# Epilogue reworked: residual sum moved to TensorE and PSUM, ELU reformulated on ScalarE, divide, ELU and measure steps interleaved on VectorE

A Trainium2 kernel in raw Bass, reviewed for correctness before it was run.

## The reference

~~~python
import numpy as np
import jax
import jax.numpy as jnp
def _softmax(x, axis=-1):
    return jax.nn.softmax(x, axis=axis)
def _gelu(x):
    return jax.nn.gelu(x, approximate=True)
def _silu(x):
    return jax.nn.silu(x)
def _sigmoid(x):
    return jax.nn.sigmoid(x)
def _layernorm(x, axis=-1, eps=1e-05):
    m = jnp.mean(x, axis=axis, keepdims=True)
    v = jnp.var(x, axis=axis, keepdims=True)
    return (x - m) / jnp.sqrt(v + eps)
def _scatter_add(tgt, idx, src, axis=0):
    return tgt.at[idx].add(src)
def _segment_sum(src, seg, n):
    return jax.ops.segment_sum(src, seg, n)
kernel_name = 'mk_gnn_resnorm_d1_gnn_r8_8cd8c2'
def setup_inputs(seed: int=0):
    np.random.seed(seed)
    _w = jnp.asarray
    def _rec_inputs():
        import jax
        import jax.numpy as jnp
        _gk = jax.random.key(seed)
        x = -0.000202 + 1 * jax.random.normal(jax.random.fold_in(_gk, 1), (6250, 128), jnp.float32)
        _s = jax.random.randint(jax.random.fold_in(_gk, 2), (100000,), 0, 6250, jnp.int32)
        _d = jax.random.randint(jax.random.fold_in(_gk, 3), (100000,), 0, 6250, jnp.int32)
        _loop = jnp.arange(6250, dtype=jnp.int32)
        src = jnp.concatenate([_s, _d, _loop])
        dst = jnp.concatenate([_d, _s, _loop])
        _o = jnp.argsort(dst, stable=True)
        src = src[_o]
        dst = dst[_o]
        edge_attr_128 = -6.47781e-05 + 0.999943 * jax.random.normal(jax.random.fold_in(_gk, 11), (206250, 128), jnp.float32)
        return (x, src, dst, edge_attr_128)
    x, src, dst, edge_attr_128 = _rec_inputs()
    def _L0_gnn_setup():
        import jax, jax.numpy as jnp
        import numpy as np
        N_NODES = 6250
        N_EDGES = 200000
        F = 128
        UNITS = 128
        def leaky_relu2(x):
            return jnp.where(x > 0, x, 0.2 * x)
        def glorot(key, shape):
            lim = np.sqrt(6.0 / (shape[0] + shape[1]))
            return jax.random.uniform(key, shape, jnp.float32, -lim, lim)
        key = jax.random.key(seed)
        ks = jax.random.split(key, 8)
        node = jax.random.normal(ks[0], (N_NODES, F), jnp.float32)
        edge = jax.random.normal(ks[1], (N_EDGES, F), jnp.float32)
        edge_index = jax.random.randint(ks[2], (N_EDGES, 2), 0, N_NODES, jnp.int64)
        W_lin = glorot(ks[3], (F, UNITS))
        b_lin = jnp.zeros((UNITS,), jnp.float32)
        W_att = glorot(ks[4], (2 * F, UNITS))
        b_att = jnp.zeros((UNITS,), jnp.float32)
        w_alpha = glorot(ks[5], (UNITS, 1))
        return {'node': node, 'edge': edge, 'edge_index': edge_index, 'W_lin': W_lin, 'b_lin': b_lin, 'W_att': W_att, 'b_att': b_att, 'w_alpha': w_alpha}
    _L0_gnn_all = _L0_gnn_setup()
    _L0_gnn_in = {k: v for k, v in _L0_gnn_all.items() if k in ('W_lin', 'b_lin', 'W_att', 'b_att', 'w_alpha')}
    del _L0_gnn_all
    return {'x': x, 'src': src, 'dst': dst, 'edge_attr_128': edge_attr_128, 'L0_gnn_W_lin': _L0_gnn_in['W_lin'], 'L0_gnn_b_lin': _L0_gnn_in['b_lin'], 'L0_gnn_W_att': _L0_gnn_in['W_att'], 'L0_gnn_b_att': _L0_gnn_in['b_att'], 'L0_gnn_w_alpha': _L0_gnn_in['w_alpha']}
def reference(x, src, dst, edge_attr_128, L0_gnn_W_lin, L0_gnn_b_lin, L0_gnn_W_att, L0_gnn_b_att, L0_gnn_w_alpha):
    import jax
    import jax.numpy as jnp
    def _L0_gnn_ref(node, edge, edge_index, W_lin, b_lin, W_att, b_att, w_alpha):
        import jax, jax.numpy as jnp
        import numpy as np
        N_NODES = 6250
        N_EDGES = 200000
        F = 128
        UNITS = 128
        def leaky_relu2(x):
            return jnp.where(x > 0, x, 0.2 * x)
        def glorot(key, shape):
            lim = np.sqrt(6.0 / (shape[0] + shape[1]))
            return jax.random.uniform(key, shape, jnp.float32, -lim, lim)
        recv = edge_index[:, 0]
        send = edge_index[:, 1]
        n_in = node[recv]
        n_out = node[send]
        wn_out = n_out @ W_lin + b_lin
        e_ij = leaky_relu2(jnp.concatenate([n_in, n_out], axis=-1) @ W_att + b_att)
        a_ij = (e_ij @ w_alpha)[:, 0]
        seg_max = jax.ops.segment_max(a_ij, recv, num_segments=N_NODES)
        seg_max = jnp.where(jnp.isfinite(seg_max), seg_max, 0.0)
        a_exp = jnp.exp(a_ij - seg_max[recv])
        denom = jax.ops.segment_sum(a_exp, recv, num_segments=N_NODES)
        alpha = a_exp / jnp.maximum(denom[recv], 1e-12)
        n_i = jax.ops.segment_sum(alpha[:, None] * wn_out, recv, num_segments=N_NODES)
        return jax.nn.elu(n_i)
    edge_index_t = jnp.stack([src, dst], axis=1)
    x = _layernorm(x + _L0_gnn_ref(x, edge_attr_128, edge_index_t, L0_gnn_W_lin, L0_gnn_b_lin, L0_gnn_W_att, L0_gnn_b_att, L0_gnn_w_alpha), axis=-1)
    return x
_drawn_inputs = setup_inputs
def setup_inputs(seed=0):
    import zlib
    import numpy as np
    out = dict(_drawn_inputs(seed))
    spreads = {'L0_gnn_b_lin': (0.0, 0.1), 'L0_gnn_b_att': (0.0, 0.8)}
    factors = {}
    for name, (base, spread) in spreads.items():
        noise = np.random.default_rng([zlib.crc32(name.encode()), seed]).standard_normal(out[name].shape)
        drawn = base * np.exp(spread * noise) if base else spread * noise
        out[name] = jnp.asarray(drawn.astype(out[name].dtype))
    for name, factor in factors.items():
        out[name] = (out[name] * factor).astype(out[name].dtype)
    return out
~~~

## The kernel before

This version passed the check below.

Parts that the change does not touch are left out, as marked.

~~~python
from contextlib import ExitStack
import concourse.bass as bass
from concourse import mybir
F32 = mybir.dt.float32
BF16 = mybir.dt.bfloat16
I32 = mybir.dt.int32
U8 = mybir.dt.uint8
ALU = mybir.AluOpType
ACT = mybir.ActivationFunctionType
AX_X = mybir.AxisListType.X
P = 128
BIG = float(2.0 ** 100)
LOW = float(2.0 ** 90)
EPS = 1e-5
SLOPE = 0.2
def gnn_kernel(nc, x, src, dst, w_lin, b_lin, w_att, b_att, w_alpha, out):
    N, F = x.shape
    E = src.shape[0]
    NB = -(-N // P)
    TAIL = N - (NB - 1) * P
    C = 4
    CHUNK = C * P
    PER = 4
    UNIT = P
    U = 8
    R = 2 * F
    PLACE = R + 1
    W = 512
    PIECE = W // 2
    LOCAL = W.bit_length() - 1
    PHASES = LOCAL + P.bit_length() - 1
    UNIT_BITS = UNIT.bit_length() - 1
    PAD_PLACES = NB * (UNIT - 1)
    PROWS = -(-PAD_PLACES // W)
    PC = PROWS * W // P
    PAD_ROW = NB * P
    SENDER_BITS = 13
    BLOCK_BITS = SENDER_BITS + UNIT_BITS
    MARK = 1 << 30
    OPEN = 3
    SETS = OPEN + 1
    WINDOWS = W * P // UNIT
    HALVES = 2
    LEFT = HALVES * (NB - 1)
    KEPT = WINDOWS - LEFT
    NO = KEPT // PER
    LEFT_ROWS = LEFT * UNIT // W
    FULL_ROWS = P - LEFT_ROWS
    FROM = [0] + [W * P + n * FULL_ROWS * W for n in range(OPEN)]
    E_L = E - FROM[OPEN]
    ROWS_L, REST_L = E_L // W, E_L % W
    LEFT_AT = [None] + [FULL_ROWS] * (OPEN - 1) + [ROWS_L + 1]
    PADS_FROM = LEFT_AT[OPEN] + LEFT_ROWS
    NL = -(-((E_L + LEFT * UNIT + PAD_PLACES) // UNIT) // PER)
    NCHS = [NO] * OPEN + [NL]
    BEGIN = [NO * s for s in range(SETS)]
    NCH = sum(NCHS)
    EACH_LEFT = LEFT * UNIT // P
# ... lines 59 to 78 left out
    PAD_AT = ends_in[0]
    SORTED = [(starts_in[runs_of(s) - 1] + stages_of(s, runs_of(s) - 1)) % 2 for s in range(SETS)]
    PREPARING = 3
    COUNTING = 11
    PADDING = 10
    GAP = 1
    LANE_RING = 4
    ROWS_EACH = 8
    ROW_CHUNKS = 13
    ROWS_TO = [UNIT * n // ROW_CHUNKS for n in range(ROW_CHUNKS + 1)]
    RING_S = 2
    COUNTS_S = 4
# ... lines 91 to 99 left out
    SORT_FROM, SORTED_AT = [None, 1], [None]
# ... lines 101 to 117 left out
    EMPTY_AT = SORTED_AT[OPEN - 1] + 3
    PADS_AT = SORT_FROM[OPEN] + PREPARING + COUNTING + LOCAL * (LOCAL - 1) // 4 + PADDING - 1
    TOTALS_AT = SORT_FROM[OPEN] + PREPARING + COUNTING + 1
    RAW_AT, LAST_AT, COUNT_AT = 12, 20, 23
# ... lines 122 to 124 left out
    GROUPS = PER
    GROUP = KEPT // GROUPS
    boundary_at = {BEGIN[s + 1] - 3: s for s in range(OPEN)}
    group_at = {BEGIN[s] + NO // GROUPS * (g + 1) + 1: (s, g) for s in range(OPEN) for g in range(GROUPS - 1)}
    X_LESS_AT = 100
# ... lines 130 to 149 left out
    QUADS = -(-NB // 4)
    PAIRS = -(-NB // 2)
    TABLE_BEFORE = [0, 1, 2, 3, 4, 5, 6, 7, 8]
    TABLE_BEHIND = {1: [9, 10], 3: [11, 12], 5: [13, 14], 6: [15], 7: [16, 17], 8: [18, 19], 9: [20, 21], 10: [22, 23]}
    TABLE_LAST = [24]
    table = nc.dram_tensor("qv_table", [(NB + 1) * P, R], F32, kind="Internal").ap()
    BYTES = R * 4
    table_bytes = table.bitcast(U8).rearrange("n r -> (n r)")
    pads_dram = nc.dram_tensor("pads", [P, PC], F32, kind="Internal").ap()
    sorted_dram = [nc.dram_tensor(f"windows{s}", [WINDOWS, UNIT], F32, kind="Internal").ap() for s in range(OPEN)]
    lanes_dram = [nc.dram_tensor(f"lane_list{s}", [P * W], BF16, kind="Internal").ap() for s in range(SETS)]
    with ExitStack() as ctx:
        def sb(name, shape, dt):
            return ctx.enter_context(nc.sbuf_tensor(name, shape, dt))
        def psum(name, shape, dt):
            return ctx.enter_context(nc.psum_tensor(name, shape, dt))
        def sem(name):
            return ctx.enter_context(nc.semaphore(name))
# ... lines 168 to 258 left out
        shrink = sb("shrink", [P, 4, PER], F32)
        spare = sb("spare", [P, 4 * CHUNK], F32)
        recip = sb("recip", [P, NB], F32)
        offset = sb("offset", [P, NB], F32)
        weightsT = spare[:, 0:2 * CHUNK].rearrange("p (s e) -> p s e", s=2)
        weights = spare[:, 2 * CHUNK:4 * CHUNK].rearrange("p (s e) -> p s e", s=2)
        stats = spare[:, 0:6 * NB].rearrange("p (b s) -> p b s", s=6)
        moments = spare[:, 6 * NB:8 * NB].rearrange("p (b s) -> p b s", s=2)
        early = rows[:].rearrange("p u c r -> p (u c r)")
        qv_out = early[:, 0:4 * R].rearrange("p (s n r) -> p s n r", s=2, r=R)
        xT = early[:, 4 * R:4 * R + 8 * P].rearrange("p (s c) -> p s c", s=2)
        elu_work = early[:, 0:NB * F].rearrange("p (b f) -> p b f", f=F)
        turned_ps = psum("turned_ps", [P, 4 * CHUNK], F32)
        aside = turned_ps[:, 0:CHUNK]
        weights_ps = turned_ps[:, CHUNK:2 * CHUNK]
        unit_sums_ps = turned_ps[:, 2 * CHUNK:4 * CHUNK].rearrange("p (i c) -> p i c", i=PER)[:, :, 0:F + 1]
        hidden_ps = psum("hidden_ps", [P, 2, CHUNK], F32)
        masked_ps = psum("masked_ps", [P, 2, CHUNK], F32)
        pair_ps = [hidden_ps[:], turned_ps[:, 2 * CHUNK:4 * CHUNK].rearrange("p (n c) -> p n c", n=2)]
        chosen = leaky[:].rearrange("p r e -> p (r e)").bitcast(BF16).rearrange("p (c n) -> p c n", c=PER)
        sender_ints = sloped[:, 0, :].bitcast(I32)
        sender_parts = sloped[:, 1, :].bitcast(BF16).rearrange("p (h n) -> p h n", h=2)
        rows_i = rows_of[:].bitcast(I32)
        kept_i = kept[:].bitcast(I32)
        onehotT_b = onehotT[:].bitcast(BF16).rearrange("p r (e h) -> p r e h", h=2)[:, :, :, 1]
        columns_i = columns[:].bitcast(I32)
        senders_of = senders[:].rearrange("q s (c n) -> q s n c", n=P)
        fresh_at = fresh[:].rearrange("p (u t) -> p u t", t=2)
        new_peaks_at = peaks[:, 2:].rearrange("p (u t) -> p u t", t=2)
        lows_at = lows[:].rearrange("p (u t) -> p u t", t=2)
        filled = sem("filled")
        emptied = sem("emptied")
        consts = sem("consts")
        consts_v = sem("consts_v")
        edges_in = [sem(f"edges_in{s}") for s in range(SETS)]
        x_in = sem("x_in")
        weights_in = sem("weights_in")
# ... lines 296 to 353 left out
        hidden_done = sem("hidden_done")
        sloped_ready = sem("sloped_ready")
        leaky_ready = sem("leaky_ready")
        masked_done = sem("masked_done")
        unit_low_ready = sem("unit_low_ready")
        new_low_ready = sem("new_low_ready")
        growth_ready = sem("growth_ready")
        weightsT_ready = sem("weightsT_ready")
        weights_done = sem("weights_done")
        weights_ready = sem("weights_ready")
        shrink_ready = sem("shrink_ready")
        low_sums_done = sem("low_sums_done")
        high_sums_done = sem("high_sums_done")
        sums_ready = sem("sums_ready")
        x_less = sem("x_less")
        finish = sem("finish")
        sqrt_done = sem("sqrt_done")
        divided = sem("divided")
        exp_done = sem("exp_done")
        mixed = sem("mixed")
        measured = sem("measured")
        spread = sem("spread")
        normed_a = sem("normed_a")
        normed_v = sem("normed_v")
        stored = sem("stored")
        SLICES = 7
        BY = NB // SLICES
        LEAD = 2
        FILLS = 9
        X_STEP = 4
        assert SLICES * BY == NB
        BATCHES = [(0, 3), (3, 5), (5, 6), (6, 7)]
        LAST_V = 4
        assert BATCHES[-1][1] * BY == NB
        def blocks_of(engine, k, times=1):
            word = nc.values_load_multi_w_load_instructions(
                packed[:, k:k + 1],
                engines=(engine,), min_val=0, max_val=(1 << 30) - 1,
                skip_runtime_bounds_check_because="they are four numbers of blocks of eight bits, each below 64")[1][0]
            turn = times.bit_length() - 1
            return [nc.s_assert_within((word & 63) * times if turn > 8 * n else word >> 8 * n - turn & 63 * times,
                                       0, (NB - 1) * times,
                                       skip_runtime_bounds_check_because="they are numbers of blocks, below NB")
                    for n in range(PER)]
        def rows_at_unit(k, c):
            if c == C - 1 and k in single_no:
                return single_rows[:, single_no[k] % RING_S, :]
            return rows[:, k % U, c, :]
        def fetched_in(n):
            return fetched[n % COUNTS_S], (n // COUNTS_S + 1) * UNIT * 16
        def place(k):
            s = min(k // NO, OPEN)
            return s, k - BEGIN[s]
        block = ctx.enter_context(nc.Block())
        @block.sync
        def _(sp):
            def load_edges(s):
                whole = FULL_ROWS if 0 < s < OPEN else P if s == 0 else ROWS_L
                for side, a in enumerate((src, dst)):
                    sp.dma_start(keys_i[0:whole, side, :],
                                 a[FROM[s]:FROM[s] + whole * W].rearrange("(p c) -> p c", c=W)).then_inc(edges_in[s], 16)
                    if s == OPEN:
                        sp.dma_start(keys_i[ROWS_L:ROWS_L + 1, side, 0:REST_L],
                                     a[E - REST_L:E].rearrange("(p c) -> p c", p=1)).then_inc(edges_in[s], 16)
            load_edges(0)
            sp.wait_ge(filled, 2)
            sp.dma_start(x_sb[:, 0:NB - 1, :],
                         x[0:(NB - 1) * P, :].rearrange("(b p) f -> p b f", p=P)).then_inc(x_in, 16)
            sp.dma_start(x_sb[0:TAIL, NB - 1, :], x[(NB - 1) * P:N, :]).then_inc(x_in, 16)
            for g in range(PAIRS):
                n = min(2, NB - 2 * g)
                sp.wait_ge(qv_ready, g + 1)
# ... lines 426 to 429 left out
            def read_kept(s):
                sp.wait_ge(scattered, 64 * (s + 1))
                sp.dma_start(kept[0:NO, :], sorted_dram[s][0:KEPT, :].rearrange("(n c) e -> n (c e)", c=PER)).then_inc(kept_in[s], 16)
                sp.dma_start(firsts[0:GROUP, 0, :].bitcast(F32),
                             sorted_dram[s][0:KEPT, 0:1].rearrange("(g m) e -> m (g e)", m=GROUP), allow_slow_non_contiguous=True).then_inc(firsts_in[s], 16)
                following = sorted_dram[s][1:KEPT + 1, 0:1].rearrange("(g m) e -> m (g e)", m=GROUP)
                sp.dma_start(firsts[0:GROUP - 1, 1, :].bitcast(F32), following[0:GROUP - 1, :],
                             allow_slow_non_contiguous=True).then_inc(firsts_in[s], 16)
                sp.dma_start(firsts[GROUP - 1:GROUP, 1, 0:GROUPS - 1].bitcast(F32),
                             following[GROUP - 1:GROUP, 0:GROUPS - 1], allow_slow_non_contiguous=True).then_inc(firsts_in[s], 16)
            def store_lanes(s):
                sp.wait_ge(lanes_ready, s + 1)
# ... lines 442 to 589 left out
        def _(act):
# ... lines 591 to 653 left out
            def stage_p(k):
                s, n = place(k)
                if n == 0:
                    act.wait_ge(blk_packed, 4 * (s + 1))
                of = blocks_of(mybir.EngineType.Activation, k, F)
                if k >= 2:
                    act.wait_ge(hidden_done, k - 1)
                for c in range(C):
                    last = a.activation(p_unit[:, k % 2, c * F:(c + 1) * F], p_all[:, bass.ds(of[c], F)], ACT.Copy)
                last.then_inc(p_staged, 1)
            def slope(k):
                act.wait_ge(hidden_done, k + 1)
                if k >= 2:
                    act.wait_ge(leaky_ready, k - 1)
                a.activation(sloped[:, k % 2, :], hidden_ps[:, k % 2, :], ACT.Copy, scale=SLOPE).then_inc(sloped_ready, 1)
            def weigh(k):
                if k >= 2:
                    act.wait_ge(weights_done, k - 1)
                act.wait_ge(new_low_ready, k + 1)
                at = place(k)[1] * 2 * PER + 2
                for n in range(PER):
                    unit = slice(n * UNIT, (n + 1) * UNIT)
                    last = a.activation(weightsT[:, k % 2, unit], masked_ps[:, k % 2, unit], ACT.Exp,
                                        bias=peaks[:, at + 2 * n:at + 2 * n + 1])
                last.then_inc(weightsT_ready, 1)
            def lessen(k):
                act.wait_ge(growth_ready, k + 1)
                if k >= 4:
                    act.wait_ge(sums_ready, (k - 3) * PER)
                a.activation(shrink[:, k % 4, :], growth[:, k % 4, :], ACT.Exp, scale=-1.0).then_inc(shrink_ready, 1)
            def copy_weights(k):
                act.wait_ge(weights_done, k + 1)
                if k >= 2:
                    act.wait_ge(high_sums_done, k - 1)
                a.activation(weights[:, k % 2, :], weights_ps, ACT.Copy).then_inc(weights_ready, 1)
            act.wait_ge(p_ready, PAIRS)
            for k in range(2):
                stage_p(k)
# ... lines 692 to 711 left out
            def besides(k):
                if k in turn_at:
                    s, run = turn_at[k]
                    act.wait_ge(aside_ps, aside_no["turn", (s, run)])
                    piece_out(s, run, aside, keys[:, 1 - ends_in[run], :]).then_inc(aside_out, 1)
                if k in rows_at:
# ... lines 718 to 730 left out
                    aside_copy(("old", s), lows_at[:, 0:NCHS[s + 1] * PER, 0], aside[:, 0:NCHS[s + 1] * PER])
                if COUNT_AT <= k < COUNT_AT + NB:
                    b = k - COUNT_AT
                    act.wait_ge(signed, b + 1)
                    act.wait_ge(raw_ready, 3)
                    a.activation(counting[:], last_blocks[:], ACT.Sign, bias=thresholds[:, b + 1:b + 2],
                                 accum_out=signs[:, b + 1:b + 2]).then_inc(signed, 1)
                b = (k - X_LESS_AT) * X_STEP
                if 0 <= b < NB:
                    at = slice(b, min(b + X_STEP, NB))
                    a.activation(x_sb[:, at, :], x_sb[:, at, :], ACT.Copy, bias=-1.0).then_inc(x_less, 1)
            def group_out(s, g):
                aside_copy(("group", (s, g)), peaks_T[0:GROUP, g, :], aside[0:GROUP, 0:P])
            for k in range(NCH):
                step(k)
            for g in range(SLICES):
                at = slice(g * BY, (g + 1) * BY)
                act.wait_ge(divided, g + 1)
                a.activation(elu_work[:, at, :], sums[:, at, 0:F], ACT.Exp).then_inc(exp_done, 1)
            for n, (first, end) in enumerate(BATCHES):
                at = slice(first * BY, end * BY)
                act.wait_ge(spread, 3 * n + 1)
                a.activation(recip[:, at], recip[:, at], ACT.Sqrt).then_inc(sqrt_done, 1)
                act.wait_ge(spread, 3 * n + 3)
                for b in range(first * BY, min(end * BY, NB - LAST_V)):
                    a.activation(x_sb[:, b, :], x_sb[:, b, :], ACT.Identity, scale=recip[:, b:b + 1],
                                 bias=offset[:, b:b + 1]).then_inc(normed_a, 1)
        @block.tensor
        def _(pe):
            t = nc.tensor
            pe.wait_ge(consts, 6)
            pe.wait_ge(filled, FILLS)
            pe.wait_ge(weights_in, 11 * 16)
            pe.wait_ge(bias_split, 7)
            pe.wait_ge(x_in, 32)
            def turn_x(q):
                if q >= 2:
                    pe.wait_ge(xT_ready, q - 1)
                for n in range(min(4, NB - 4 * q)):
                    mm = t.transpose(masked_ps[:, q % 2, n * P:(n + 1) * P], x_sb[:, 4 * q + n, :], identf[:])
                mm.then_inc(xT_ps, 1)
            def project(g):
                pe.wait_ge(xT_ready, g // 2 + 1)
                if g >= 2:
                    pe.wait_ge(p_ready, g - 1)
                    pe.wait_ge(qv_ready, g - 1)
                for n in range(min(2, NB - 2 * g)):
# ... lines 778 to 780 left out
                    mm = t.matmul(whole, onesb[:], bias_parts[:], start=False, stop=True, skip_group_check=True)
                mm.then_inc(pqv_ps, 1)
            def table_pair(g):
                if g % 2 == 0 and g // 2 + 1 < QUADS:
# ... lines 785 to 791 left out
            for run in range(runs_of(0) - 1):
                for h in (0, 1):
# ... lines 794 to 796 left out
                    for at in range(0, PIECE, P):
                        mm = t.transpose(turned_ps[:, h * CHUNK + at:h * CHUNK + at + P],
                                         keys[:, ends_in[run], h * PIECE + at:h * PIECE + at + P], identf[:])
                    mm.then_inc(turned, 1)
                for g in TABLE_BEHIND.get(run, []):
                    table_pair(g)
            def aside_free(name):
                pe.wait_ge(aside_out, aside_no[name] - 1)
            def turn_rows(s):
# ... lines 806 to 809 left out
                for c in range(C):
                    mm = t.transpose(aside[:, c * P:(c + 1) * P], keys[:, SORTED[s], c * P:(c + 1) * P], identf[:])
                mm.then_inc(aside_ps, 1)
                if s == 0:
                    for c in range(C):
                        mm = t.transpose(weights_ps[:, c * P:(c + 1) * P], keys[:, SORTED[s], c * P:(c + 1) * P], identf[:])
                    mm.then_inc(turned, 1)
            def spread_ranks(s):
                pe.wait_ge(windowed, 7 * s + 7)
                aside_free(("order", s))
                t.matmul(aside, onesf[:], ranks[:], start=True, stop=True).then_inc(aside_ps, 1)
            def turn_kept(s):
                pe.wait_ge(kept_in[s], 16)
                aside_free(("cols", s))
                for c in range(C):
                    mm = t.transpose(aside[:, c * P:c * P + NO], kept[0:NO, c * P:(c + 1) * P], identf[0:NO, 0:NO])
                mm.then_inc(aside_ps, 1)
            def choose_senders():
                pe.wait_ge(aside_out, aside_no["rows", 0])
                pe.wait_ge(parts_made, 5)
                for c in range(PER):
                    pe.wait_ge(chosen_ready, c + 1)
                    for h in (0, 1):
                        mm = t.matmul(weights_ps[:, 0:KEPT], sender_parts[:, h, c * UNIT:(c + 1) * UNIT], chosen[:, c, 0:KEPT],
                                      start=(c == 0 and h == 0), stop=(c == PER - 1 and h == 1))
                mm.then_inc(chosen_ps, 1)
            turn_rows(0)
            spread_ranks(0)
# ... lines 838 to 841 left out
            def hidden(k):
# ... lines 843 to 850 left out
                for c in range(C):
# ... lines 852 to 854 left out
                    mm = t.matmul(whole[:, unit], p_unit[:, k % 2, unit], onehotT[:, k % 4, unit],
                                  start=False, stop=True, skip_group_check=True)
                mm.then_inc(hidden_done, 1)
            def mask(k):
                pe.wait_ge(leaky_ready, k + 1)
# ... lines 860 to 862 left out
                t.matmul(whole, other[:], onehotT_b[:, k % 4, :], start=True, stop=False)
                t.matmul(whole, w_cols[:], leaky[:, k % 2, :], start=False, stop=True).then_inc(masked_done, 1)
            def turn_weights(k):
                pe.wait_ge(weightsT_ready, k + 1)
                if k >= 1:
                    pe.wait_ge(weights_ready, k)
                for c in range(C):
                    mm = t.transpose(weights_ps[:, c * P:(c + 1) * P], weightsT[:, k % 2, c * P:(c + 1) * P], identf[:])
                mm.then_inc(weights_done, 1)
            def unit_sums(k, first, end, done):
                pe.wait_ge(weights_ready, k + 1)
                if k >= 1:
                    pe.wait_ge(sums_ready, (k - 1) * PER + end)
                for c in range(first, end):
                    mm = t.matmul(unit_sums_ps[:, c, :], weights[:, k % 2, c * P:(c + 1) * P],
                                  rows_at_unit(k, c)[:, F:PLACE], start=True, stop=True)
                mm.then_inc(done, 1)
            def low_sums(k):
                unit_sums(k, 0, PER // 2, low_sums_done)
# ... lines 882 to 905 left out
            def besides(k):
                if k in turn_at:
# ... lines 908 to 912 left out
                    for c in range(C):
                        mm = t.transpose(aside[:, c * P:(c + 1) * P], keys[:, ends_in[run], c * P:(c + 1) * P], identf[:])
                    mm.then_inc(aside_ps, 1)
                if k in rows_at:
                    turn_rows(rows_at[k])
# ... lines 918 to 921 left out
                if k == TOTALS_AT:
                    pe.wait_ge(counted, 2 + 2 * 10 + 1)
                    aside_free(("totals", OPEN))
                    t.matmul(aside[:, 0:NB + 1], onesf[:], all_signs[:], start=True, stop=True).then_inc(aside_ps, 1)
                if k in absent_at:
                    s = absent_at[k]
                    pe.wait_ge(lasts_ready, s + 1)
                    aside_free(("absent", s))
                    for g in range(GROUPS):
                        mm = t.matmul(aside[0:NB, 0:1], last_of[0:GROUP, g, :], onesf[0:GROUP, 0:1],
                                      start=(g == 0), stop=(g == GROUPS - 1))
                    mm.then_inc(aside_ps, 1)
                if k in group_at:
                    turn_peaks(*group_at[k])
                if k in boundary_at:
                    s = boundary_at[k]
                    turn_peaks(s, GROUPS - 1)
                    pe.wait_ge(carry_ready, s + 1)
                    aside_free(("lows", s))
                    for g in range(GROUPS):
                        t.matmul(aside[0:NB, 0:P], last_of[0:GROUP, g, :], peaks_T[0:GROUP, g, :], start=(g == 0), stop=False)
                    t.matmul(aside[0:NB, 0:P], carry[:], lows_T[:], start=False, stop=True).then_inc(aside_ps, 1)
                    pe.wait_ge(unit_block_ready, s + 1)
                    aside_free(("old", s))
                    units = NCHS[s + 1] * PER
                    t.matmul(aside[:, 0:units], lows_T[:], unit_block[:, 0:units], start=True, stop=True).then_inc(aside_ps, 1)
            def turn_peaks(s, g):
                pe.wait_ge(new_low_ready, BEGIN[s] + NO // GROUPS * (g + 1))
                aside_free(("group", (s, g)))
                t.transpose(aside[0:GROUP, 0:P], new_peaks_at[:, g * GROUP:(g + 1) * GROUP, 0], identf[:]).then_inc(aside_ps, 1)
            for k in range(NCH):
                step(k)
        @block.vector
        def _(dve):
            v = nc.vector
            v.memset(bias_f[:], 0.0).then_inc(filled, 1)
            v.memset(x_sb[:, NB - 1, :], 0.0).then_inc(filled, 1)
            v.memset(identf[:], 0.0).then_inc(filled, 1)
            v.memset(other[:], -BIG).then_inc(filled, 1)
            v.memset(onesf[:], 1.0).then_inc(filled, 1)
            v.memset(onesb[:], 1.0).then_inc(filled, 1)
            v.memset(pad_rows[:], 0.0).then_inc(filled, 1)
            v.memset(single_rows[:, :, R:PLACE], 1.0).then_inc(filled, 1)
            v.memset(peaks[:, 0:1], 0.5 * BIG).then_inc(filled, 1)
            dve.wait_ge(consts, 4)
            v.tensor_copy(part_f[:], part_i[:]).then_inc(consts_v, 1)
            v.tensor_copy(window_no[:], window_i[:]).then_inc(consts_v, 1)
            v.tensor_scalar(thresholds[:], block_i[:], -1.0, 0.5, ALU.mult, ALU.add).then_inc(consts_v, 1)
            v.tensor_scalar(bit_i[:], part_i[:], 1, None, ALU.bitwise_and).then_inc(consts_v, 1)
            v.tensor_copy(block_f[:], block_i[:]).then_inc(consts_v, 1)
            v.memset(signs[:, 0:1], float(W)).then_inc(signed, 1)
            dve.wait_ge(consts_v, 4)
            v.tensor_scalar(row_sign[:], bit_i[:], -2.0, 1.0, ALU.mult, ALU.add).then_inc(consts_v, 1)
            v.tensor_scalar(pad_row_bit[:], pad_i[:], LOCAL, 1, ALU.arith_shift_right, ALU.bitwise_and).then_inc(pad_steps, 1)
            v.tensor_scalar(pad_col[:], pad_i[:], W - 1, None, ALU.bitwise_and).then_inc(pad_steps, 1)
            dve.wait_ge(pad_steps, 2)
            v.tensor_scalar(pad_up[:], pad_col[:], -2.0, float(W - 1), ALU.mult, ALU.add).then_inc(pad_steps, 1)
            v.tensor_scalar(pad_turn[:], pad_row_bit[:], -1.0, 1.0, ALU.mult, ALU.add).then_inc(pad_steps, 1)
            v.tensor_scalar(pad_sign[:], pad_row_bit[:], 2.0, -1.0, ALU.mult, ALU.add).then_inc(pad_steps, 1)
            dve.wait_ge(pad_steps, 5)
            v.tensor_tensor(pad_up[:], pad_up[:], pad_turn[:], ALU.mult).then_inc(pad_steps, 1)
            dve.wait_ge(pad_steps, 6)
            v.tensor_tensor(pad_up[:], pad_up[:], pad_i[:], ALU.add).then_inc(pad_steps, 1)
            dve.wait_ge(pad_steps, 7)
            v.tensor_copy(pad_col[:], pad_up[:]).then_inc(pad_steps, 1)
# ... lines 987 to 993 left out
            def pack_keys(s, packing):
                first, second = keys_i[packing, 0, :], keys_i[packing, 1, :]
                v.tensor_scalar(first, first, SENDER_BITS, MARK, ALU.logical_shift_left, ALU.bitwise_or).then_inc(prepared[s], 1)
                dve.wait_ge(prepared[s], 1)
                v.tensor_tensor(first, first, second, ALU.bitwise_or).then_inc(prepared[s], 1)
            def sign_rows(s):
                dve.wait_ge(prepared[s], 2)
                v.tensor_scalar(keys[:, 0, :], keys[:, 0, :], row_sign[:], None, ALU.mult).then_inc(prepared[s], 1)
            def make_pad_rows():
# ... lines 1003 to 1005 left out
                dve.wait_ge(pad_rows_ready, 1)
                v.tensor_scalar(pad_rows[:, 0:F], pad_rows[:, 0:F], LOW, None, ALU.add).then_inc(pad_rows_ready, 2)
                v.tensor_scalar(w_cols[:], onesf[:], w_col[:], None, ALU.mult).then_inc(w_cols_ready, 1)
            def compare(src, dst, dist):
# ... lines 1010 to 1018 left out
            def find_windows(s):
                n = 7 * s
                dve.wait_ge(aside_ps if s == 0 else aside_out, aside_no["rows", s])
                windows = (aside if s == 0 else rows_of[:]).rearrange("p (c e) -> p c e", c=PER)
                v.tensor_reduce(limits[:, 0, :], windows, AX_X, ALU.max).then_inc(windowed, 1)
                v.tensor_reduce(limits[:, 1, :], windows, AX_X, ALU.min).then_inc(windowed, 1)
                dve.wait_ge(windowed, n + 2)
                v.tensor_scalar(limit_blocks[:], limits[:].bitcast(I32), BLOCK_BITS, 63, ALU.arith_shift_right,
# ... lines 1027 to 1030 left out
                v.scalar_tensor_tensor(out=rank_block[:], in0=mixed_up[:], scalar=64.0, in1=limit_blocks[:, 0, :],
                                       op0=ALU.mult, op1=ALU.max).then_inc(windowed, 1)
                dve.wait_ge(windowed, n + 5)
                v.scalar_tensor_tensor(out=rank[:], in0=rank_block[:], scalar=float(WINDOWS), in1=window_no[:],
                                       op0=ALU.mult, op1=ALU.add).then_inc(windowed, 1)
                dve.wait_ge(windowed, n + 6)
                v.tensor_tensor(ranks[:].rearrange("p (c n) -> p c n", c=PER), identf[:].unsqueeze(1).to_broadcast([P, PER, P]),
                                rank[:].unsqueeze(2).to_broadcast([P, PER, P]), ALU.mult).then_inc(windowed, 1)
            def find_places(s, half):
# ... lines 1040 to 1042 left out
                for c in (0, 1) if half == 0 else (2, 3):
                    last = v.tensor_scalar(lower[:, c % 2, :], aside, rank[:, c:c + 1], None, ALU.is_lt, ALU.add,
                                           accum_out=place_f[:, c:c + 1])
                    last.then_inc(aside_out if c == PER - 1 else ranked, 1)
                if half:
                    dve.wait_ge(ranked, 3 * (s + 1))
# ... lines 1049 to 1361 left out
            def leaky_relu(k):
# ... lines 1363 to 1365 left out
                v.tensor_tensor(leaky[:, k % 2, :], hidden_ps[:, k % 2, :], sloped[:, k % 2, :],
                                ALU.max).then_inc(leaky_ready, 1)
            def lowest(k):
                dve.wait_ge(masked_done, k + 1)
                n = place(k)[1]
                v.tensor_reduce(lows_at[:, n * PER:(n + 1) * PER, 1], masked_ps[:, k % 2, :].rearrange("p (i e) -> p i e", i=PER), AX_X,
                                ALU.max, negate=True).then_inc(unit_low_ready, 1)
            def new_peaks(k):
                s, n = place(k)
# ... lines 1375 to 1383 left out
                v.tensor_tensor_scan(peaks[:, at + 1:at + 1 + 2 * PER], fresh[:, k * (2 * PER):(k + 1) * (2 * PER)],
                                     lows[:, at:at + 2 * PER], first, ALU.max, ALU.min).then_inc(new_low_ready, 1)
            def grow(k):
                dve.wait_ge(new_low_ready, k + 1)
# ... lines 1388 to 1392 left out
            def add_sums(k, i, of):
# ... lines 1394 to 1401 left out
                v.scalar_tensor_tensor(out=at, in0=at, scalar=shrink[:, k % 4, i:i + 1], in1=unit_sums_ps[:, i, :],
                                       op0=ALU.mult, op1=ALU.add).then_inc(sums_ready, 1)
            make_onehot(0)
            for k in range(4):
# ... lines 1406 to 1450 left out
                    new_peaks(k + 2)
                add_sums(k, 1, of)
                if k + 3 < NCH:
                    leaky_relu(k + 3)
                besides(k)
                add_sums(k, 2, of)
                if k + 2 < NCH:
                    grow(k + 2)
                if k + 5 < NCH:
                    make_onehot(k + 5)
                add_sums(k, 3, of)
            for k in range(NCH):
                step(k)
            dve.wait_ge(sums_ready, NCH * PER)
            v.tensor_scalar(recip[:], sums[:, :, F], 1e-12, None, ALU.max).then_inc(finish, 1)
            dve.wait_ge(finish, 1)
            v.reciprocal(recip[:], recip[:]).then_inc(finish, 1)
            dve.wait_ge(finish, 2)
            for g in range(SLICES):
                at = slice(g * BY, (g + 1) * BY)
                n = sums[:, at, 0:F]
                v.tensor_tensor(n, n, recip[:, at].unsqueeze(2).to_broadcast([P, BY, F]), ALU.mult).then_inc(divided, 1)
            dve.wait_ge(x_less, -(-NB // X_STEP))
            for n, (first, end) in enumerate(BATCHES):
                for g in range(first, end):
                    at = slice(g * BY, (g + 1) * BY)
                    y = x_sb[:, at, :]
                    dve.wait_ge(exp_done, g + 1)
                    v.scalar_tensor_tensor(out=y, in0=elu_work[:, at, :], scalar=1.0, in1=y,
                                           op0=ALU.min, op1=ALU.add).then_inc(mixed, 1)
                    dve.wait_ge(mixed, 2 * g + 1)
                    v.scalar_tensor_tensor(out=y, in0=sums[:, at, 0:F], scalar=0.0, in1=y,
                                           op0=ALU.max, op1=ALU.add).then_inc(mixed, 1)
                    dve.wait_ge(mixed, 2 * g + 2)
                    for b in range(g * BY, (g + 1) * BY):
                        last = v.bn_stats(stats[:, b, :], x_sb[:, b, :])
                    last.then_inc(measured, 1)
                    dve.wait_ge(measured, 2 * g + 1)
                    for b in range(g * BY, (g + 1) * BY):
                        last = v.bn_aggr(moments[:, b, :], stats[:, b, :])
                    last.then_inc(measured, 1)
                at = slice(first * BY, end * BY)
                dve.wait_ge(measured, 2 * end)
                v.tensor_scalar(recip[:, at], moments[:, at, 1], EPS, None, ALU.add).then_inc(spread, 1)
                dve.wait_ge(sqrt_done, n + 1)
                v.reciprocal(recip[:, at], recip[:, at]).then_inc(spread, 1)
                dve.wait_ge(spread, 3 * n + 2)
                v.scalar_tensor_tensor(out=offset[:, at], in0=moments[:, at, 0], scalar=-1.0, in1=recip[:, at],
                                       op0=ALU.mult, op1=ALU.mult).then_inc(spread, 1)
            for b in range(NB - LAST_V, NB):
                v.tensor_scalar(x_sb[:, b, :], x_sb[:, b, :], moments[:, b, 0:1], recip[:, b:b + 1],
                                ALU.subtract, ALU.mult).then_inc(normed_v, 1)
_INS = ["x", "src", "dst", "L0_gnn_W_lin", "L0_gnn_b_lin", "L0_gnn_W_att", "L0_gnn_b_att", "L0_gnn_w_alpha"]
def kernel(**inputs):
    import numpy as _np
    import concourse.bacc as _bacc
    from concourse import mybir as _mybir
    from concourse.bass_utils import run_bass_kernel_spmd as _run
    nc = _bacc.Bacc("TRN2", target_bir_lowering=False, num_devices=1)
    arrays, args = {}, []
    for name in _INS:
        a = _np.ascontiguousarray(inputs[name])
        arrays[f"in_{name}"] = a
        args.append(nc.dram_tensor(f"in_{name}", a.shape, _mybir.dt.from_np(a.dtype), kind="ExternalInput").ap())
    shape = inputs["x"].shape
    args.append(nc.dram_tensor("out_0", shape, F32, kind="ExternalOutput").ap())
    gnn_kernel(nc, *args)
    r = _run(nc, [arrays], core_ids=[0])
    return r.results[0]["out_0"]
~~~

## The change

The final stage takes the residual addition off the Vector engine. TensorE adds `x - 1` and the ELU part in PSUM through two identity matmuls per bank, and layer-norm statistics and the final scaling then read the sum straight from PSUM. ELU plus one is computed as `max(n + 1, exp(min(n, 0)))`, with ScalarE doing a negated Relu and an Exp, and VectorE one `scalar_tensor_tensor`. Seven slices of seven blocks rotate through four PSUM places, and VectorE issues its divides up to three slices ahead so that the engines overlap.

~~~diff
--- before.py
+++ after.py
@@ -273,8 +273,10 @@
         weights_ps = turned_ps[:, CHUNK:2 * CHUNK]
         unit_sums_ps = turned_ps[:, 2 * CHUNK:4 * CHUNK].rearrange("p (i c) -> p i c", i=PER)[:, :, 0:F + 1]
         hidden_ps = psum("hidden_ps", [P, 2, CHUNK], F32)
         masked_ps = psum("masked_ps", [P, 2, CHUNK], F32)
+        y_places = [turned_ps[:, 0:2 * CHUNK], turned_ps[:, 2 * CHUNK:4 * CHUNK],
+                    hidden_ps[:].rearrange("p n c -> p (n c)"), masked_ps[:].rearrange("p n c -> p (n c)")]
         pair_ps = [hidden_ps[:], turned_ps[:, 2 * CHUNK:4 * CHUNK].rearrange("p (n c) -> p n c", n=2)]
         chosen = leaky[:].rearrange("p r e -> p (r e)").bitcast(BF16).rearrange("p (c n) -> p c n", c=PER)
         sender_ints = sloped[:, 0, :].bitcast(I32)
         sender_parts = sloped[:, 1, :].bitcast(BF16).rearrange("p (h n) -> p h n", h=2)
@@ -368,10 +370,12 @@
         x_less = sem("x_less")
         finish = sem("finish")
         sqrt_done = sem("sqrt_done")
         divided = sem("divided")
+        below = sem("below")
         exp_done = sem("exp_done")
-        mixed = sem("mixed")
+        elu_ready = sem("elu_ready")
+        summed = sem("summed")
         measured = sem("measured")
         spread = sem("spread")
         normed_a = sem("normed_a")
         normed_v = sem("normed_v")
@@ -382,9 +386,9 @@
         FILLS = 9
         X_STEP = 4
         assert SLICES * BY == NB
         BATCHES = [(0, 3), (3, 5), (5, 6), (6, 7)]
-        LAST_V = 4
+        LAST_V = 3
         assert BATCHES[-1][1] * BY == NB
         def blocks_of(engine, k, times=1):
             word = nc.values_load_multi_w_load_instructions(
                 packed[:, k:k + 1],
@@ -403,8 +407,10 @@
             return fetched[n % COUNTS_S], (n // COUNTS_S + 1) * UNIT * 16
         def place(k):
             s = min(k // NO, OPEN)
             return s, k - BEGIN[s]
+        def y_ps(b, n=1):
+            return y_places[b // BY % len(y_places)][:, b % BY * F:(b % BY + n) * F]
         block = ctx.enter_context(nc.Block())
         @block.sync
         def _(sp):
             def load_edges(s):
@@ -745,16 +751,18 @@
                 step(k)
             for g in range(SLICES):
                 at = slice(g * BY, (g + 1) * BY)
                 act.wait_ge(divided, g + 1)
-                a.activation(elu_work[:, at, :], sums[:, at, 0:F], ACT.Exp).then_inc(exp_done, 1)
+                a.activation(elu_work[:, at, :], sums[:, at, 0:F], ACT.Relu, scale=-1.0).then_inc(below, 1)
+                act.wait_ge(below, g + 1)
+                a.activation(elu_work[:, at, :], elu_work[:, at, :], ACT.Exp, scale=-1.0).then_inc(exp_done, 1)
             for n, (first, end) in enumerate(BATCHES):
                 at = slice(first * BY, end * BY)
                 act.wait_ge(spread, 3 * n + 1)
                 a.activation(recip[:, at], recip[:, at], ACT.Sqrt).then_inc(sqrt_done, 1)
                 act.wait_ge(spread, 3 * n + 3)
                 for b in range(first * BY, min(end * BY, NB - LAST_V)):
-                    a.activation(x_sb[:, b, :], x_sb[:, b, :], ACT.Identity, scale=recip[:, b:b + 1],
+                    a.activation(x_sb[:, b, :], y_ps(b), ACT.Identity, scale=recip[:, b:b + 1],
                                  bias=offset[:, b:b + 1]).then_inc(normed_a, 1)
         @block.tensor
         def _(pe):
             t = nc.tensor
@@ -950,8 +958,24 @@
                 aside_free(("group", (s, g)))
                 t.transpose(aside[0:GROUP, 0:P], new_peaks_at[:, g * GROUP:(g + 1) * GROUP, 0], identf[:]).then_inc(aside_ps, 1)
             for k in range(NCH):
                 step(k)
+            def add_up(a, g, start):
+                for first, n in ((0, 4), (4, BY - 4)):
+                    b = g * BY + first
+                    mm = t.matmul(y_ps(b, n), identf[:], a[:, b:b + n, :].rearrange("p b f -> p (b f)"), start=start, stop=not start,
+                                  skip_group_check=True)
+                return mm
+            pe.wait_ge(finish, 1)
+            pe.wait_ge(x_less, -(-NB // X_STEP))
+            add_up(x_sb, 0, True)
+            for g in range(SLICES):
+                pe.wait_ge(elu_ready, g + 1)
+                add_up(elu_work, g, False).then_inc(summed, 1)
+                if g + 1 < SLICES:
+                    if g + 1 >= len(y_places):
+                        pe.wait_ge(normed_a, (g + 2 - len(y_places)) * BY)
+                    add_up(x_sb, g + 1, True)
         @block.vector
         def _(dve):
             v = nc.vector
             v.memset(bias_f[:], 0.0).then_inc(filled, 1)
@@ -1465,31 +1489,38 @@
             v.tensor_scalar(recip[:], sums[:, :, F], 1e-12, None, ALU.max).then_inc(finish, 1)
             dve.wait_ge(finish, 1)
             v.reciprocal(recip[:], recip[:]).then_inc(finish, 1)
             dve.wait_ge(finish, 2)
-            for g in range(SLICES):
+            def divide(g):
                 at = slice(g * BY, (g + 1) * BY)
                 n = sums[:, at, 0:F]
                 v.tensor_tensor(n, n, recip[:, at].unsqueeze(2).to_broadcast([P, BY, F]), ALU.mult).then_inc(divided, 1)
-            dve.wait_ge(x_less, -(-NB // X_STEP))
+            def elu(g):
+                at = slice(g * BY, (g + 1) * BY)
+                dve.wait_ge(exp_done, g + 1)
+                v.scalar_tensor_tensor(out=elu_work[:, at, :], in0=sums[:, at, 0:F], scalar=1.0, in1=elu_work[:, at, :],
+                                       op0=ALU.add, op1=ALU.max).then_inc(elu_ready, 1)
+            def measure(g):
+                dve.wait_ge(summed, g + 1)
+                for b in range(g * BY, (g + 1) * BY):
+                    last = v.bn_stats(stats[:, b, :], y_ps(b))
+                last.then_inc(measured, 1)
+                dve.wait_ge(measured, 2 * g + 1)
+                for b in range(g * BY, (g + 1) * BY):
+                    last = v.bn_aggr(moments[:, b, :], stats[:, b, :])
+                last.then_inc(measured, 1)
+            for g in range(3):
+                divide(g)
+            dve.wait_ge(divided, 1)
+            elu(0)
             for n, (first, end) in enumerate(BATCHES):
                 for g in range(first, end):
-                    at = slice(g * BY, (g + 1) * BY)
-                    y = x_sb[:, at, :]
-                    dve.wait_ge(exp_done, g + 1)
-                    v.scalar_tensor_tensor(out=y, in0=elu_work[:, at, :], scalar=1.0, in1=y,
-                                           op0=ALU.min, op1=ALU.add).then_inc(mixed, 1)
-                    dve.wait_ge(mixed, 2 * g + 1)
-                    v.scalar_tensor_tensor(out=y, in0=sums[:, at, 0:F], scalar=0.0, in1=y,
-                                           op0=ALU.max, op1=ALU.add).then_inc(mixed, 1)
-                    dve.wait_ge(mixed, 2 * g + 2)
-                    for b in range(g * BY, (g + 1) * BY):
-                        last = v.bn_stats(stats[:, b, :], x_sb[:, b, :])
-                    last.then_inc(measured, 1)
-                    dve.wait_ge(measured, 2 * g + 1)
-                    for b in range(g * BY, (g + 1) * BY):
-                        last = v.bn_aggr(moments[:, b, :], stats[:, b, :])
-                    last.then_inc(measured, 1)
+                    if g + 3 < SLICES:
+                        divide(g + 3)
+                    if g + 1 < SLICES:
+                        dve.wait_ge(divided, g + 2)
+                        elu(g + 1)
+                    measure(g)
                 at = slice(first * BY, end * BY)
                 dve.wait_ge(measured, 2 * end)
                 v.tensor_scalar(recip[:, at], moments[:, at, 1], EPS, None, ALU.add).then_inc(spread, 1)
                 dve.wait_ge(sqrt_done, n + 1)
@@ -1497,9 +1528,9 @@
                 dve.wait_ge(spread, 3 * n + 2)
                 v.scalar_tensor_tensor(out=offset[:, at], in0=moments[:, at, 0], scalar=-1.0, in1=recip[:, at],
                                        op0=ALU.mult, op1=ALU.mult).then_inc(spread, 1)
             for b in range(NB - LAST_V, NB):
-                v.tensor_scalar(x_sb[:, b, :], x_sb[:, b, :], moments[:, b, 0:1], recip[:, b:b + 1],
+                v.tensor_scalar(x_sb[:, b, :], y_ps(b), moments[:, b, 0:1], recip[:, b:b + 1],
                                 ALU.subtract, ALU.mult).then_inc(normed_v, 1)
 _INS = ["x", "src", "dst", "L0_gnn_W_lin", "L0_gnn_b_lin", "L0_gnn_W_att", "L0_gnn_b_att", "L0_gnn_w_alpha"]
 def kernel(**inputs):
     import numpy as _np
~~~

## The check

The check is the build for the chip, then a run in the instruction-level simulator with its race detector on. The run must end, and the outputs must be finite and agree with the reference within bounds. The ways it can end:

A. it passes
B. a data race: two accesses to the same memory (SBUF, PSUM or DRAM) that nothing orders, a PSUM bank conflict among them
C. a semaphore race: a wait that different increments can meet, or an increment or clear that is not ordered with a wait and can change what the wait sees
D. deadlock or hang: instructions wait on each other for ever, whether the build finds the cycle, the simulator stops, or the run times out
E. NaN or inf turns up in an output or on the way
F. wrong values: finite, but they differ from the reference by more than the check allows
G. a read of memory that was never written or still holds another tile's data, or an access out of bounds
H. the build refuses the kernel: no space, an operand or instruction that the hardware rules do not allow, or a check of the builder such as low-precision accumulation
I. the chip stops the program with an error

## The review, before the run

Sizes: NB = 49, BY = 7, SLICES = 7, F = 128, NCH = 415. BATCHES cover slices 0-2, 3-4, 5 and 6.

**Cross-engine order of the epilogue (least trust).** The three in-order streams have to be walked together.

- VectorE runs `for g in range(3): divide(g)`, so `divided` reaches 3, then `elu(0)`.
- In batch 0 it runs `if g + 3 < SLICES: divide(g + 3)` for g = 0, 1, 2. Those are divides 3, 4 and 5, so `divided` reaches 6.
- `elu(1)` to `elu(3)` and `measure(0)` to `measure(2)` also run. They need `exp_done` up to 4 and `summed` up to 3, and both are reachable.
- Batch 0 then closes. VectorE increments `spread` once and stops at `dve.wait_ge(sqrt_done, n + 1)`, that is `sqrt_done >= 1`.
- `divide(6)` is issued only at g = 3, in batch 1, behind that wait.
- ScalarE runs its whole `for g in range(SLICES)` loop before any Sqrt. At g = 6 it executes `act.wait_ge(divided, 7)`.
- `divided` stands at 6 and only VectorE's `divide(6)` raises it. The first `.then_inc(sqrt_done, 1)` lies after that loop in ScalarE's stream.

So VectorE waits for ScalarE's first Sqrt, and ScalarE waits for VectorE's seventh divide. TensorE cannot break the cycle. After `summed` = 4 it waits at `pe.wait_ge(normed_a, 7)`, and `normed_a` comes from ScalarE after Sqrt. The old code issued all seven divides before the first batch, so ScalarE's loop could always finish. The three-slice lead is one short of what batch 0 needs. Both queues are in order, so nothing can overtake.

**PSUM places.** Each `y_places` entry is 1024 fp32 columns, two banks. The two matmuls cover columns 0-511 and 512-895, one bank each. `start=True` clears a whole bank per quadrant, as the PSUM page of the Trainium skill says. Each bank holds only one open group, so the accumulate is sound.

**Earlier owners of those banks.** `pe.wait_ge(finish, 1)` follows `sums_ready >= NCH * PER` on VectorE. By then the `aside`, `weights_ps`, `hidden_ps` and `masked_ps` readers have completed, through `weights_ready`, `weightsT_ready` and `sloped_ready`. The visible schedules of `aside` use end before the last set. Safe.

**Reuse of a place.** Slices 4, 5 and 6 wait for `normed_a` of 7, 14 and 21, which are the last ScalarE reads of slices 0, 1 and 2. The counts are right. VectorE's three last blocks belong to slice 6, which is not reused.

**`elu_work` over `rows`.** Its first write follows `divided`, hence the final sums. Relu to Exp is ordered by `below`, Exp to VectorE by `exp_done`, and VectorE to TensorE by `elu_ready`. Safe.

**`x_sb`.** `x_less` receives 13 increments (k = 100 to 112), and the wait is for 13. The final writes follow `spread`, `measured` and `summed`, so TensorE has read the block.

**`stats` and `moments` over `spare`.** They are written after the last unit sums. Safe.

**Numerics.** For n > 0, n + 1 exceeds exp(0). For n <= 0, exp(n) >= n + 1. Adding `x - 1` gives x + elu(n). An identity matmul would spread a NaN from a padded row, but `x_sb` block 48 is zero-filled and padded nodes appear to have finite sums.

**Build rules.** `bn_stats`, `tensor_scalar` and activations each take a single PSUM tensor input and write SBUF. The fp32 matmuls are at most 512 columns. Net two more semaphores. The stores that use `LAST_V` and `normed_v` lie in omitted lines, a small residual doubt.

No race is visible ahead of the stall, and the wait cycle does not depend on timing.

Chances: A 2%, B 1%, C 1%, D 93%, E 0.5%, F 0.5%, G 0.5%, H 1%, I 0.5%.

Forecast: D

## The result

The version deadlocked.

~~~text
DeadlockException: Deadlock detected!
simulate(): machine quiescent with 55 timeline(s) still parked — deadlock:
  core 0 I-13453: parked on SemWait { wait: SyncWait { sync_type: semaphore, id: 222, ant_name: Some("normed_a"), wait_mode: sem_ge_imm, wait_value: Some(21), wait_reg: None }, receive_overhead_ns: 0 }
  core 0 I-42613: parked on SemWait { wait: SyncWait { sync_type: semaphore, id: 215, ant_name: Some("divided"), wait_mode: sem_ge_imm, wait_value: Some(7), wait_reg: None }, receive_overhead_ns: 8 }
  core 0 I-42615: parked on DeviceAcquire { device: Engine { engine: Activation, component: WAIT_STAGE }, role: OTHER, parts: DeviceParts { mask: 65535, mode: 0 } }
  core 0 I-42617: parked on DeviceAcquire { device: Engine { engine: Activation, component: WAIT_STAGE }, role: OTHER, parts: DeviceParts { mask: 65535, mode: 0 } }
  core 0 I-42619: parked on DeviceAcquire { device: Engine { engine: Activation, component: WAIT_STAGE }, role: OTHER, parts: DeviceParts { mask: 65535, mode: 0 } }
  core 0 I-42620: parked on DeviceAcquire { device: Engine { engine: Activation, component: WAIT_STAGE }, role: OTHER, parts: DeviceParts { mask: 65535, mode: 0 } }
  core 0 I-42621: parked on DeviceAcquire { device: Engine { engine: Activation, component: WAIT_STAGE }, role: OTHER, parts: DeviceParts { mask: 65535, mode: 0 } }
  core 0 I-42622: parked on DeviceAcquire { device: Engine { engine: Activation, component: WAIT_STAGE }, role: OTHER, parts: DeviceParts { mask: 65535, mode: 0 } }
  core 0 I-42623: parked on DeviceAcquire { device: Engine { engine: Activation, component: WAIT_STAGE }, role: OTHER, parts: DeviceParts { mask: 65535, mode: 0 } }
  core 0 I-42624: parked on DeviceAcquire { device: Engine { engine: Activation, component: WAIT_STAGE }, role: OTHER, parts: DeviceParts { mask: 65535, mode: 0 } }
  core 0 I-42627: parked on DeviceAcquire { device: Engine { engine: Activation, component: ISSUE_QUEUE }, role: OTHER, parts: DeviceParts { mask: 65535, mode: 0 } }
  core 0 I-55865: parked on DeviceAcquire { device: Engine { engine: PE, component: WAIT_STAGE }, role: OTHER, parts: DeviceParts { mask: 65535, mode: 0 } }
  core 0 I-55865: parked on SemWait { wait: SyncWait { sync_type: semaphore, id: 222, ant_name: Some("normed_a"), wait_mode: sem_ge_imm, wait_value: Some(7), wait_reg: None }, receive_overhead_ns: 29 }
  core 0 I-55866: parked on DeviceAcquire { device: Engine { engine: PE, component: WAIT_STAGE }, role: OTHER, parts: DeviceParts { mask: 65535, mode: 0 } }
[cut]
~~~

## The repair

A later version passed the same check. Against the failing version:

~~~diff
--- before.py
+++ after.py
@@ -1502,26 +1502,26 @@
             def measure(g):
                 dve.wait_ge(summed, g + 1)
                 for b in range(g * BY, (g + 1) * BY):
                     last = v.bn_stats(stats[:, b, :], y_ps(b))
                 last.then_inc(measured, 1)
                 dve.wait_ge(measured, 2 * g + 1)
                 for b in range(g * BY, (g + 1) * BY):
                     last = v.bn_aggr(moments[:, b, :], stats[:, b, :])
                 last.then_inc(measured, 1)
-            for g in range(3):
+            for g in range(4):
                 divide(g)
             dve.wait_ge(divided, 1)
             elu(0)
             for n, (first, end) in enumerate(BATCHES):
                 for g in range(first, end):
-                    if g + 3 < SLICES:
-                        divide(g + 3)
+                    if g + 4 < SLICES:
+                        divide(g + 4)
                     if g + 1 < SLICES:
                         dve.wait_ge(divided, g + 2)
                         elu(g + 1)
                     measure(g)
                 at = slice(first * BY, end * BY)
                 dve.wait_ge(measured, 2 * end)
                 v.tensor_scalar(recip[:, at], moments[:, at, 1], EPS, None, ALU.add).then_inc(spread, 1)
                 dve.wait_ge(sqrt_done, n + 1)
                 v.reciprocal(recip[:, at], recip[:, at]).then_inc(spread, 1)
~~~

## Which parts matter

Each of these was run through the same check:

- only the part of the repair at lines 1511 to 1511 (from `for g in range(3):`) of the failing version: failed with a data race ("RaceCondition: Single-core race (core 0) / READ(sums) without proper synchronization with prior op WRITE(sums) which is DVE instruction #5072, but this READ is only synchronized with DVE instructions through #5069. / Prior Instruction I-85418 : DVE TensorTensor out=[dt.float32@sums_set+2709:[[6321, 128], [129, 7], [1, 128]]] in=[dt.float32@sums_set+2709:[[6321, 128], [129, 7], [1, 128]], dt.float32@recip_set+21:[[49, 128], [1, 7], [0, 128]]] op=AluOpType.mult  update:S[divided]++1")
- only the part of the repair at lines 1517 to 1518 (from `if g + 3 < SLICES:`) of the failing version: deadlocked, as before

## Why

The cause is the divide lead on VectorE, set against the fixed order of ScalarE's epilogue.

In ScalarE's stream the loop `for g in range(SLICES):` stands first. Each trip executes `act.wait_ge(divided, g + 1)`, so the trip g = 6 needs `divided` at 7. The batch loop follows, and it holds the only increments of `sqrt_done` (`ACT.Sqrt).then_inc(sqrt_done, 1)`) and of `normed_a`.

In VectorE's stream `for g in range(3): divide(g)` gives three increments of `divided`. Batch 0, `(0, 3)`, has the trips g = 0, 1, 2, which issue `divide(g + 3)` for slices 3, 4 and 5. The count is then 6. Batch 0 ends with `dve.wait_ge(sqrt_done, n + 1)`, that is 1. `divide(6)` comes only at g = 3, in batch 1, behind that wait.

So ScalarE's wait for `divided` 7 precedes its first Sqrt. VectorE's wait for that Sqrt precedes the seventh divide. Each engine holds what the other waits for, whatever the timing.

The tool shows ScalarE's side directly: I-42613 is parked on `divided` with `wait_value: Some(7)`, and other instructions are held at the Activation wait stage and issue queue. TensorE is a third party. After slice 3 it reaches `pe.wait_ge(normed_a, (g + 2 - len(y_places)) * BY)`, which is 7 at g = 3, and I-55865 is parked on exactly that value. `normed_a` rises only after Sqrt, so TensorE waits on the cycle without being part of it.

The repair changes two places. `for g in range(4):` issues slices 0 to 3 up front, and `if g + 4 < SLICES:` with `divide(g + 4)` issues slices 4, 5 and 6 in batch 0. `divided` is 7 before VectorE waits for `sqrt_done`, so ScalarE's first loop can end and Sqrt can run. This is a cure: every slice is still divided once and the cycle is gone. With three trips in batch 0 the lead L must satisfy L + 3 >= 7, so four is the smallest that works in this layout.

The runs of parts show that both places are needed.

- The first alone issues slices 0, 1, 2, 3 and then 3, 4, 5 in batch 0. `divided` reaches 7, but slice 3 is divided twice. The reported WRITE lies at `sums_set+2709`, and 2709 = 21 * 129, the first block of slice 3. The second `divide(3)` reads slice 3 in place on VectorE, which has waited only for `divided` 1, and that covers only `divide(0)`. The tool therefore stops with a race between the two `divide(3)` on VectorE. That the named write is the first `divide(3)` is an inference from the count: #5072 is three after #5069, `divide(0)`.
- The second alone issues 0, 1, 2 and then 4, 5, 6. Slice 3 is never divided, `divided` stops at 6 and the deadlock stays.

The PSUM places, the identity matmuls, the Relu and Exp pair, `elu_ready`, `summed` and `LAST_V` are the same in the failing and the repaired version. None of them causes the stall.

Two points are not settled. The listing is cut, and VectorE's own entry on `sqrt_done` is not in the part shown; it follows from the code. The instruction behind I-13453, parked on `normed_a` 21, cannot be placed from the printed lines; TensorE is still at 7, so it is probably a store in the omitted SyncE lines.

## On a chip

Yes, the kernel would hang: the waits form a cycle in the code itself, independent of simulator timing. The Trainium skill's PSUM page gives ScalarE's and VectorE's queues as strict FIFO, so nothing could overtake the blocked waits, and its "Debugging Trainium Hangs" page lists an unsatisfiable set of semaphore waits among the causes of kernel hangs. No chip run is shown.

## The review in hindsight

The review was right, and the deciding step was to count `divided` up to a named point in VectorE's stream. It added three up-front divides to three in batch 0, stopped at `dve.wait_ge(sqrt_done, n + 1)` and noted: "`divide(6)` is issued only at g = 3, in batch 1, behind that wait." It then placed ScalarE's `act.wait_ge(divided, 7)` before the first Sqrt in that engine's stream. Those two positions close the cycle.

The tool confirmed two of its numbers, `divided` 7 on ScalarE and `normed_a` 7 on TensorE. It also called the lead "one short of what batch 0 needs", which is the size of the repair. The runs show no flaw in this argument.

The failing run ended in the deadlock and its printed lines report no race, which agrees with the remark that no race is visible ahead of the stall. The remarks on the reuse of PSUM places could not be tested by that run, which stopped before slice 4 took over a place. The repaired version, which leaves those parts as they were, passed.

## What to carry to other kernels

When a loop that produced everything ahead of a later phase is turned into a producer that runs a fixed distance ahead, count how many items exist at each point where the producer first waits for its consumer. If the consumer finishes a whole loop over all items before it gives that answer, all items must be issued before the wait. A lead has two halves, the prologue count and the offset inside the loop: changing one without the other repeats or skips an item. Here that gave a race in one run and the same deadlock in the other.
